# A change to a kernel

A Trainium2 kernel in raw Bass. Each change is traced through the code before it is run; then its result is given, and at the end why.

## The inputs

From the reference program:

~~~python
kernel_name = 'mk_seq_preln_d1_jaxref_r4_a9ee1f'
~~~

The reference program's inputs, by name, type and shape:

~~~text
L0_attn_x: float32 [2, 4096, 256]
L0_attn_Wq: float32 [256, 256]
L0_attn_Wk: float32 [256, 256]
L0_attn_Wv: float32 [256, 256]
L0_attn_Wo: float32 [256, 256]
L0_attn_lambda_q1: float32 [16]
L0_attn_lambda_k1: float32 [16]
L0_attn_lambda_q2: float32 [16]
L0_attn_lambda_k2: float32 [16]
L0_attn_ln_w: float32 [32]
L0_attn_ln_b: float32 [32]
L0_ffn_w_gate: float32 [256, 8]
L0_ffn_c_fc: float32 [8, 256, 768]
L0_ffn_c_proj: float32 [8, 384, 256]
~~~

## The kernel

This version passes the check below. Parts that the changes do not touch are left out, as marked.

~~~python
import math
import concourse.bass as bass
from concourse import mybir
from contextlib import ExitStack
P = 128
E = 256
H = 8
D = 16
DV = 2 * D
CAP = 1024
NEXP = 8
FF = 384
EPS_LN = 1e-5
EPS_RMS = 1e-8
LAMBDA_INIT = 0.8 - 0.6 * math.exp(-0.3 * 12)
SCORE_SCALE = 1.0 / D ** 0.25
COL_EXP, COL_W, COL_TOK, ROW = E, E + 2, E + 4, E + 8
OUT_OF_TABLE = float(1 << 20)
LN_EXP_SET = 6
# ... lines 20 to 28 stand in the diff
F32R = mybir.dt.float32r
BF16 = mybir.dt.bfloat16
I32 = mybir.dt.int32
U32 = mybir.dt.uint32
ALU = mybir.AluOpType
ACT = mybir.ActivationFunctionType
AX_X = mybir.AxisListType.X
def build_block(nc, x, wq, wk, wv, wo, lq1, lk1, lq2, lk2, ln_w, ln_b, w_gate, c_fc, c_proj, out):
    NTOK = x.shape[0] * x.shape[1]
    NT = NTOK // P
    NG = NT // GROUP
# ... lines 40 to 45 left out
    with ExitStack() as ctx:
# ... lines 47 to 50 left out
        def sem(name):
            return ctx.enter_context(nc.semaphore(name))
        two = range(2)
        ident = sb("ident", [P, P])
        tri = sb("tri", [P, P], BF16)
        ones = sb("ones", [P, P], BF16)
        eiota = sb("eiota", [P, NEXP])
        x_ring = sb("x_ring", [P, RING, XW])
        NHT = FF // P
        w1 = [sb(f"w1{b}", [P, 2, 2 * FF]) for b in two]
        w2 = [sb(f"w2{b}", [P, NHT, E]) for b in two]
        w1_hi, w1_lo = ([sb(f"w1_{part}{b}", [P, 2, 2 * FF], F32R) for b in two] for part in ("hi", "lo"))
        w2_hi, w2_lo = ([sb(f"w2_{part}{b}", [P, NHT, E], F32R) for b in two] for part in ("hi", "lo"))
        e_hit = [sb(f"e_hit{b}", [P, CB, 2]) for b in two]
        e_w2 = [sb(f"e_w2{b}", [P, CB, 2]) for b in two]
        e_w = [sb(f"e_w{b}", [P, CB]) for b in two]
        e_tok = [sb(f"e_tok{b}", [P, CB], I32) for b in two]
        with ExitStack() as first:
            def one(name, shape, dt=F32):
                return sb(name, shape, dt, first)
            def pair(name, shape, dt=F32):
                return [one(f"{name}{b}", shape, dt) for b in two]
            w_raw = one("w_raw", [P, 2, 3 * E + NEXP])
            wqkv = one("wqkv", [P, 2, 3 * E + AUX])
# ... lines 75 to 86 left out
            lam_in = one("lam_in", [P, 2, 2, D])
            lam_prod = one("lam_prod", [P, 2, D])
            lam_sum = one("lam_sum", [P, 2])
            lam_exp = one("lam_exp", [P, 2])
            neg_lam = one("neg_lam", [P, 1])
# ... lines 92 to 96 left out
            stat = one("stat", [P, RING, 2])
            stat_ln = one("stat_ln", [P, RING, 2])
            rstd = one("rstd", [P, RING, 2])
            rstd_sq = one("rstd_sq", [P, RING])
            neg_mr = one("neg_mr", [P, RING])
# ... lines 102 to 116 stand in the diff
            aT_ln = pair("aT_ln", [P, 2 * P])
            aT_rms = pair("aT_rms", [P, 2 * P])
# ... lines 119 to 135 stand in the diff
        silu = [sb(f"silu{b}", [P, CB * P]) for b in two]
        hidden = [sb(f"hidden{b}", [P, CB * P]) for b in two]
        y_sb = [sb(f"y_sb{b}", [P, CB, E]) for b in two]
        bank_t = pb("bank_t", [P, 4, P])
        bank_s = pb("bank_s", [P, 4, P])
        bank_qk = [pb(f"bank_qk{b}", [P, 2, E]) for b in two]
# ... lines 142 to 147 stand in the diff
                [bank_v[:, :], bank_a[0][:, :]]]
        p2_y = [bank_wo, bank_a[1]]
        x_loaded = [sem(f"x_loaded{c}") for c in range(4)]
        wqkv_loaded, w_loaded, wo_loaded = sem("wqkv_loaded"), sem("w_loaded"), sem("wo_loaded")
        consts, pool_chain = sem("consts"), sem("pool_chain")
        lam_chain, lam_ready, bias_chain = sem("lam_chain"), sem("lam_ready"), sem("bias_chain")
        filled = sem("filled")
        means_done, weights_centred, qk_means_used = sem("means_done"), sem("weights_centred"), sem("qk_means_used")
        wo_transposed, woT_copied, gate_folded, gate_copied, bias_done, bias_ready = (
            sem(n) for n in "wo_transposed woT_copied gate_folded gate_copied bias_done bias_ready".split())
        x_transposed, xT_copied, qk_done, v_done, k_copied, aux_copied, v_copied = (
# ... lines 159 to 168 stand in the diff
            sem(n) for n in "glog_ready gmax_ready gsub_ready gexp_done gsum_ready gtop_ready grec_ready gidx_ready".split())
        gweights_ready, gexperts_ready, gtokens_ready, ghot_ready, gmask_ready, gcount_ready, before_ready, pos_ready = (
            sem(n) for n in "gweights_ready gexperts_ready gtokens_ready ghot_ready gmask_ready gcount_ready before_ready pos_ready".split())
        over_ready, slot8_ready, sel_ready, slotf_ready, slot_ready = (
            sem(n) for n in "over_ready slot8_ready sel_ready slotf_ready slot_ready".split())
        scattered = [sem(f"scattered{r}") for r in range(ROWS)]
        x1_stored = sem("x1_stored")
        e_loaded = [sem(f"e_loaded{b}") for b in two]
        xe_loaded = [sem(f"xe_loaded{b}") for b in two]
        w_hi_ready, w_lo_ready = sem("w_hi_ready"), sem("w_lo_ready")
        hit_ready, wsel_ready, wts_ready, toks_ready = sem("hit_ready"), sem("wsel_ready"), sem("wts_ready"), sem("toks_ready")
        xe_transposed, x_hi_ready, x_lo_ready = (
            sem(n) for n in "xe_transposed x_hi_ready x_lo_ready".split())
        h_done, silu_done, gated, h_hi_ready, h_lo_ready = (
            sem(n) for n in "h_done silu_done gated h_hi_ready h_lo_ready".split())
        y_done = sem("y_done")
        y_scaled = sem("y_scaled")
        y_added = [sem(f"y_added{b}") for b in two]
        def past(eng, s, t, back=0, per=1):
            if isinstance(t, int):
                if t - back < 0:
                    return
            eng.wait_ge(s, (t - (back - 1)) * per)
        LAG_MAX = 16
        def row_free(eng, t, r):
            if isinstance(t, int) and t < ROWS:
# ... lines 195 to 199 left out
        def live(i, lag):
            return not isinstance(i, int) or 0 <= i - lag < NT
        def group_step(i, u, q, lag):
            if (u - lag) % GROUP or not live(i, lag):
                return None, None
            return q - lag // GROUP, ((u - lag) // GROUP) % 2
        def upto(eng, s, t, back=0):
            past(eng, s, min(t, NT - 1) if isinstance(t, int) else t, back)
# ... lines 208 to 217 left out
        def chunk_live(m, lag):
            return not isinstance(m, int) or 0 <= m - lag < CHUNKS
        def second_layer_after(m):
            return NHT - 1 if isinstance(m, int) and m == CHUNKS else 0
# ... lines 222 to 226 left out
        def _(sp):
# ... lines 228 to 233 left out
            for j, w in enumerate((wq, wk, wv)):
                sp.dma_start(w_raw[:, :, j * E:(j + 1) * E], w.rearrange("(k p) n -> p k n", p=P)).then_inc(wqkv_loaded, 16)
            sp.dma_start(w_raw[:, :, 3 * E:], w_gate.rearrange("(k p) n -> p k n", p=P)).then_inc(wqkv_loaded, 16)
            load_x(1)
            sp.dma_start(wo_aug[:, :, 0:E], wo.rearrange("(k p) n -> p k n", p=P)).then_inc(wo_loaded, 16)
            for i, v in enumerate((lq1, lk1, lq2, lk2)):
                sp.dma_start(lam_in[:, i // 2, i % 2, :], v.rearrange("(a d) -> a d", a=1).to_broadcast([P, D])).then_inc(w_loaded, 16)
# ... lines 241 to 245 left out
            sp.wait_ge(consts, 2)
# ... lines 247 to 252 left out
            for g in range(NG):
# ... lines 254 to 256 left out
                if g + RING // GROUP < NG:
# ... lines 258 to 263 left out
            def load_chunk(n, b):
# ... lines 265 to 269 left out
                s = src[n] if isinstance(n, int) else src[bass.ds(n, 1)].rearrange("n p b w -> (n p) b w")
# ... lines 271 to 286 left out
        def _(pool):
# ... lines 288 to 293 left out
            chain(pool.memset(ident[:, :], 0.0))
            pool.wait_ge(pool_chain, n)
            chain(pool.affine_select(out=ident[:, :], in_=ident[:, :], compare_op=ALU.not_equal, fill=1.0, base=0,
# ... lines 297 to 300 left out
            chain(pool.memset(wqkv[:, :, 3 * E + NEXP:], -1.0 / E))
            pool.wait_ge(pool_chain, n)
            pool.nop().then_inc(consts, 1)
# ... lines 304 to 313 left out
            for i, (t, step, base) in enumerate(((eiota, 1, 0), (elimit, CAP, CAP))):
# ... lines 315 to 320 left out
            chain(pool.memset(g_before[0][:, :], 0.0))
# ... lines 322 to 327 left out
            pool.nop().then_inc(consts, 1)
            def products(t, b):
                past(pool, w_ready, t)
                past(pool, v_copied, t)
                past(pool, a_summed, t, 2)
                pool.tensor_tensor(
                    v_prod[b][:, :, :].rearrange("p m (n e) -> p m n e", n=H),
                    w_att[b][:, :, :].rearrange("p n m -> p m n").unsqueeze(3).to_broadcast([P, H, H, DV]),
                    v_sb[b][:, :].rearrange("p (m e) -> p m e", m=H).unsqueeze(2).to_broadcast([P, H, H, DV]),
                    ALU.mult).then_inc(multiplied, 1)
            def row_waits(g):
                past(pool, slot_ready, g)
                past(pool, gweights_ready, g)
# ... lines 341 to 343 left out
                if isinstance(g, int) and g == 0:
                    pool.wait_ge(filled, 16 * (NEXP + 1))
            def scatter(r):
                gb, j = r // GROUP, r % GROUP
                for k in range(2):
                    pool.indirect_dma_start(
                        out=table, out_offset=bass.IndirectOffsetOnAxis(ap=g_slot[gb][:, j, k:k + 1], axis=0),
# ... lines 351 to 353 left out
            def step(i, u, q):
                if live(i, 0):
# ... lines 356 to 359 left out
                if live(i, SCATTER):
                    scatter((u - SCATTER) % ROWS)
            run_tiles(pool, step)
            def weights_low(e):
                for k, (w, hi, lo) in enumerate(((w1, w1_hi, w1_lo), (w2, w2_hi, w2_lo))):
# ... lines 365 to 368 left out
                    pool.tensor_tensor(lo[b][:, :, :].rearrange("p k n -> p (k n)"), w[b][:, :, :].rearrange("p k n -> p (k n)"),
                                       hi[b][:, :, :].rearrange("p k n -> p (k n)"), ALU.subtract).then_inc(w_lo_ready, 1)
            def add_chunk(n):
                past(pool, toks_ready, n)
                if n == 0:
                    pool.wait_ge(x1_stored, 16 * NG)
                if n % NCH == 0:
                    for b in two:
                        if n > 0:
                            pool.wait_ge(y_added[b], 16 * CB * (NCH // 2) * (n // NCH))
                for k in range(CB):
                    pool.wait_ge(y_scaled, n * CB + k + 1)
                    pool.indirect_dma_start(
                        out=out, out_offset=bass.IndirectOffsetOnAxis(ap=e_tok[n % 2][:, k:k + 1], axis=0),
                        in_=y_sb[n % 2][:, k, :], in_offset=None, compute_op=ALU.add,
# ... lines 384 to 389 left out
            for b in two:
                pool.wait_ge(y_added[b], 16 * CB * (NCH // 2) * NEXP)
        @block.scalar
        def _(act):
            act.add_instruction(mybir.InstLoadActFuncSet(name=nc.get_next_instruction_name(), ins=[], outs=[], act_func_set_id=LN_EXP_SET))
            act.wait_ge(consts, 1)
# ... lines 396 to 398 left out
            def copy_woT():
                act.wait_ge(wo_transposed, 1)
                nc.scalar.copy(woT[:, :, :].rearrange("p a b -> p (a b)"), bank_a[0][:, :]).then_inc(woT_copied, 1)
            def copy_gate():
                act.wait_ge(gate_folded, 1)
                nc.scalar.copy(wo_aug[:, :, E:], bank_a[1][:, 0:2 * AUX].rearrange("p (k c) -> p k c", k=2)).then_inc(gate_copied, 1)
            def copy_xT(t, b):
                past(act, x_transposed, t)
                past(act, v_done, t, 2)
                nc.scalar.copy(xT[b][:, :, :], bank_t[:, 0:2, :]).then_inc(xT_copied, 1)
            def copy_k(t, b):
                past(act, qk_done, t)
                past(act, qk_multiplied, t, 2)
                nc.scalar.activation(k_sb[b][:, :], bank_qk[b][:, 1, :], ACT.Copy, scale=SCORE_SCALE).then_inc(k_copied, 1)
            def copy_aux(t, u, g):
                past(act, v_done, t)
                past(act, glog_ready, g, RING // GROUP)
                nc.scalar.copy(x_ring[:, u, E:E + AUX], bank_v[:, E:E + AUX]).then_inc(aux_copied, 1)
# ... lines 417 to 424 left out
            def roots(i, s):
                if live(i, 2):
                    past(act, sq1_ready, i - 2)
                if live(i, 9):
                    past(act, sq2_ready, i - 9)
                nc.scalar.activation(stat_ln[:, s, :], stat[:, s, :], ACT.Ln, bias=eps_ln[:, :], scale=1.0 / E).then_inc(stat_log, 1)
                past(act, stat_log, i - 2)
                nc.scalar.activation(rstd_sq[:, s:s + 1], stat_ln[:, s, 0:1], ACT.Exp, scale=-1.0)
                nc.scalar.activation(rstd[:, s, :], stat_ln[:, s, :], ACT.Exp, scale=-0.5).then_inc(rstd_ready, 1)
            def copy_v(t, b, s):
# ... lines 435 to 444 stand in the diff
                nc.scalar.activation(probs[b][:, :, :], s_sub[b][:, :, :], ACT.Exp, scale=rstd_sq[:, s:s + 1]).then_inc(exp_done, 1)
            def square_a(t, b):
                past(act, a_summed, t)
                past(act, ms_done, t, 2)
                nc.scalar.activation(aT_sq[b][:, :], bank_a[b][:, 0:E], ACT.Square).then_inc(a_squared, 1)
# ... lines 450 to 463 left out
            def exp_gate(g, gb):
                past(act, gsub_ready, g)
                past(act, gidx_ready, g, 2)
                past(act, gsum_ready, g, 2)
                nc.scalar.activation(g_exp[gb][:, :, :], g_sub[gb][:, :, :], ACT.Exp).then_inc(gexp_done, 1)
            def step(i, u, q):
# ... lines 470 to 477 stand in the diff
                    copy_xT(i, u % 2)
                if live(i, 10):
                    normalise2(i - 10, (u - 10) % RING, (u - 10) % ROWS, (u - 2) % RING)
                if live(i, 2):
                    copy_aux(i - 2, (u - 2) % RING, q if u % GROUP >= 2 else q - 1)
                    squares1(i - 2, (u - 2) % RING, col)
                if live(i, 3):
                    exp_scores(i - 3, (u - 3) % 2, (u - 2) % RING)
                if live(i, 2) or live(i, 9):
                    roots(i, col)
                if live(i, 1):
                    copy_k(i - 1, (u - 1) % 2)
                if isinstance(i, int) and i == 1:
                    lambda_exps()
                if isinstance(i, int) and i == 3:
                    copy_woT()
                if isinstance(i, int) and i == 4:
                    copy_gate()
                if live(i, 2):
                    copy_v(i - 2, u % 2, col)
                if live(i, 6):
# ... lines 499 to 502 left out
                if live(i, 5):
                    square_a(i - 5, (u - 5) % 2)
            run_tiles(act, step)
            def weights_high(e, b):
# ... lines 507 to 509 left out
                nc.scalar.copy(w1_hi[b][:, :, :], w1[b][:, :, :]).then_inc(w_hi_ready, 1)
                past(act, y_done, e, 2, NCH * 2)
                nc.scalar.copy(w2_hi[b][:, :, :], w2[b][:, :, :]).then_inc(w_hi_ready, 1)
            def input_high(n, b):
                past(act, h_done, n, 2, NHT)
                past(act, x_lo_ready, n, 2, 2)
                for k in range(2):
                    act.wait_ge(xe_transposed, n * 2 + k + 1)
                    nc.scalar.copy(x_hi[b][:, k, :], p2_xT[k]).then_inc(x_hi_ready, 1)
# ... lines 519 to 522 left out
            def hidden_high(n, b, j, q):
# ... lines 524 to 527 left out
                nc.scalar.copy(h_hi[b][:, j, :], hidden[q][:, :]).then_inc(h_hi_ready, 1)
            def scale_output(n, b):
                act.wait_ge(wts_ready, n + 1)
                if not isinstance(n, int) or n >= 2:
# ... lines 532 to 552 left out
        def _(pe):
            pe.wait_ge(consts, 1)
            def weight_means():
                pe.wait_ge(wqkv_loaded, 16 * 4)
                for k in range(2):
                    last = nc.tensor.matmul(bank_qk[0][:, :, :].rearrange("p a e -> p (a e)"), mean_w[:, :], w_raw[:, k, 0:2 * E],
                                            start=(k == 0), stop=(k == 1))
                last.then_inc(means_done, 1)
                for k in range(2):
                    last = nc.tensor.matmul(bank_v[:, 0:E + NEXP], mean_w[:, :], w_raw[:, k, 2 * E:], start=(k == 0), stop=(k == 1))
                last.then_inc(means_done, 1)
            def transpose_wo():
                pe.wait_ge(wo_loaded, 16)
                for j in range(2):
                    for k in range(2):
                        last = nc.tensor.transpose(bank_a[0][:, j * E + k * P:j * E + (k + 1) * P], wo_aug[:, k, j * P:(j + 1) * P], ident[:, :])
                last.then_inc(wo_transposed, 1)
            def fold_gate():
                pe.wait_ge(woT_copied, 1)
                for k in range(2):
                    for j in range(2):
                        last = nc.tensor.matmul(bank_a[1][:, k * AUX:(k + 1) * AUX], woT[:, j, k * P:(k + 1) * P], wqkv[:, j, 3 * E:],
                                                start=(j == 0), stop=(j == 1))
                last.then_inc(gate_folded, 1)
            def bias_row():
                pe.wait_ge(gate_copied, 1)
                pe.wait_ge(lam_ready, 3)
                for k in range(2):
                    last = nc.tensor.matmul(bank_wo[:, 0:E + AUX], lnwb_s[:, 1:2].to_broadcast([P, P]), wo_aug[:, k, :],
                                            start=(k == 0), stop=(k == 1))
                last.then_inc(bias_done, 1)
            def transpose_x(t, u, g):
# ... lines 585 to 587 left out
                if g is not None:
                    past(pe, slot8_ready, g)
                for k in range(2):
                    last = nc.tensor.transpose(bank_t[:, k, :], x_ring[:, u, k * P:(k + 1) * P], ident[:, :])
# ... lines 592 to 598 stand in the diff
                    last = nc.tensor.matmul(bank_qk[b][:, :, :].rearrange("p a e -> p (a e)"), xT[b][:, k, :],
                                            wqkv[:, k, 0:2 * E], start=(k == 0), stop=(k == 1))
                last.then_inc(qk_done, 1)
            def project_v(t, b):
                past(pe, aux_copied, t, 1)
                past(pe, v_copied, t, 1)
                for k in range(2):
# ... lines 606 to 624 stand in the diff
                if isinstance(t, int) and t < 2:
                    pe.wait_ge((woT_copied, gate_copied)[t], 1)
                for m in range(H):
                    for k in range(2):
                        last = nc.tensor.matmul(bank_a[b][:, k * P:(k + 1) * P], v_prod[b][:, m, k * P:(k + 1) * P], ident[:, :],
                                                is_transpose=True, start=(m == 0 and k == 0), stop=(m == H - 1), skip_group_check=True)
# ... lines 631 to 634 left out
            def out_project(t, b):
                past(pe, an_ready, t)
                past(pe, x1_ready, t, 1)
                if isinstance(t, int) and t == 0:
# ... lines 639 to 642 left out
            def positions(g, gb, i):
                past(pe, gmask_ready, g)
                past(pe, before_ready, g, 1)
                upto(pe, xT_copied, i)
                nc.tensor.matmul(slots_ps, tri[:, :], g_mask[gb][:, :, :], start=True, stop=False)
                nc.tensor.matmul(slots_ps, ones[:, :], g_before[gb][:, :].unsqueeze(1).to_broadcast([P, GROUP, NEXP]),
                                 start=False, stop=False)
                for j in range(GROUP - 1):
                    after = GROUP - 1 - j
                    nc.tensor.matmul(slots_ps[:, j + 1:, :], ones[:, :],
                                     g_mask[gb][:, j, :].unsqueeze(1).to_broadcast([P, after, NEXP]), start=False, stop=False)
                nc.tensor.matmul(slots_ps, ones[0:1, :], ebase[:, :].unsqueeze(1).to_broadcast([1, GROUP, NEXP]),
                                 start=False, stop=True).then_inc(pos_ready, 1)
            POS = 14
# ... lines 657 to 674 stand in the diff
                    transpose_wo()
                if isinstance(i, int) and i == 3:
                    fold_gate()
                if isinstance(i, int) and i == 4:
                    bias_row()
                if live(i, 8):
                    out_project(i - 8, u % 2)
                g, gb = group_step(i, u, q, POS)
                if g is not None:
                    positions(g, gb, i)
# ... lines 685 to 691 stand in the diff
                    past(pe, x_lo_ready, n * 2 + k, 2)
                    for q in range(CB):
                        last = nc.tensor.transpose(p2_xT[k][:, q * P:(q + 1) * P], xe[b][:, q, k * P:(k + 1) * P], ident[:, :])
                    last.then_inc(xe_transposed, 1)
# ... lines 696 to 729 left out
                        second_layer(m - 2, b2, wb2)
            run_chunks(pe, chunk_step)
        @block.vector
        def _(dve):
# ... lines 734 to 749 stand in the diff
                                        ALU.subtract).then_inc(weights_centred, 1)
            def lambda_terms():
                dve.wait_ge(w_loaded, W_LOADS)
                nc.vector.tensor_tensor(lam_prod[:, :, :], lam_in[:, :, 0, :], lam_in[:, :, 1, :], ALU.mult).then_inc(lam_chain, 1)
                nc.vector.tensor_scalar(lnwb_s[:, 0:1], lnwb[:, 0:1], 1.0 - LAMBDA_INIT, None, ALU.mult).then_inc(lam_ready, 1)
                nc.vector.tensor_scalar(lnwb_s[:, 1:2], lnwb[:, 1:2], 1.0 - LAMBDA_INIT, None, ALU.mult).then_inc(lam_ready, 1)
                dve.wait_ge(lam_chain, 1)
                nc.vector.tensor_reduce(lam_sum[:, :], lam_prod[:, :, :], AX_X, ALU.add).then_inc(lam_chain, 1)
            def lambda_difference():
                dve.wait_ge(lam_ready, 3)
                nc.vector.tensor_tensor(neg_lam[:, :], lam_exp[:, 1:2], lam_exp[:, 0:1], ALU.subtract).then_inc(lam_chain, 1)
                dve.wait_ge(lam_chain, 3)
                nc.vector.tensor_scalar(neg_lam[:, :], neg_lam[:, :], LAMBDA_INIT, None, ALU.subtract).then_inc(lam_chain, 1)
                dve.wait_ge(lam_chain, 4)
            def bias_split():
# ... lines 765 to 770 left out
                dve.wait_ge(consts, 2)
# ... lines 772 to 774 left out
                after(nc.vector.tensor_tensor(bias_r[0][:, :], bias_f[:, :], bias_h[0][:, :], ALU.subtract))
                after(nc.vector.tensor_copy(bias_h[1][:, :], bias_r[0][:, :]))
                after(nc.vector.tensor_tensor(bias_r[1][:, :], bias_r[0][:, :], bias_h[1][:, :], ALU.subtract))
                after(nc.vector.tensor_copy(bias_h[2][:, :], bias_r[1][:, :]))
                after(nc.vector.tensor_scalar(bias_s[0][:, :], bias_h[0][:, :], ident[:, 0:1], None, ALU.mult))
                after(nc.vector.scalar_tensor_tensor(out=bias_s[1][:, :], in0=bias_h[1][:, :], scalar=ident[:, 1:2], in1=bias_s[0][:, :],
# ... lines 781 to 829 stand in the diff
                nc.vector.scalar_tensor_tensor(out=aT_n[b][:, :], in0=bank_a[b][:, 0:E], scalar=lnwb_s[:, 0:1], in1=aT_rms[b][:, :],
                                               op0=ALU.mult, op1=ALU.mult).then_inc(an_ready, 1)
            def attention_added(t, u):
                past(dve, wo_done, t)
                nc.vector.tensor_tensor(x_ring[:, u, 0:E + AUX], bank_wo[:, 0:E + AUX], x_ring[:, u, 0:E + AUX], ALU.add).then_inc(x1_ready, 1)
            def gate_logits(g, gb, u0):
                s0 = (u0 + 8) % RING
                past(dve, x1_ready, g, 0, GROUP)
                past(dve, rstd_ready, g * GROUP + GROUP - 1 + 7)
                nc.vector.tensor_tensor(g_log[gb][:, :, :], x_ring[:, u0:u0 + GROUP, E:E + NEXP],
                                        rstd[:, s0:s0 + GROUP, 1].unsqueeze(2).to_broadcast([P, GROUP, NEXP]),
# ... lines 841 to 850 stand in the diff
                nc.vector.tensor_reduce(g_sum[gb][:, :], g_exp[gb][:, :, :], AX_X, ALU.add).then_inc(gsum_ready, 1)
                for j in range(GROUP):
                    last = nc.vector.max(g_top[gb][:, j, :], g_exp[gb][:, j, :])
                last.then_inc(gtop_ready, 1)
# ... lines 855 to 861 stand in the diff
                last.then_inc(gidx_ready, 1)
            def row_weights(g, gb):
# ... lines 864 to 870 stand in the diff
                                      g_idx[gb][:, :, 0:2]).then_inc(gexperts_ready, 1)
            def row_tokens(g, gb):
                src = tok_all[:, g * GROUP:(g + 1) * GROUP] if isinstance(g, int) else tok_all[:, bass.ds(g * GROUP, GROUP)]
# ... lines 874 to 893 stand in the diff
                                        ALU.is_ge).then_inc(over_ready, 1)
            def slot_pushed(g, gb):
                past(dve, over_ready, g)
                nc.vector.scalar_tensor_tensor(out=g_slot8[gb][:, :, :], in0=g_over[gb][:, :, :], scalar=OUT_OF_TABLE,
# ... lines 898 to 911 stand in the diff
                gt, bt = group_step(i, u, q, TOPS)
                gh, bh = group_step(i, u, q, HOTS)
                gs, bs = group_step(i, u, q, SLOTS_AT)
                gc, bc = group_step(i, u, q, SELECTS)
                if isinstance(i, int) and i == 0:
                    centre_weights()
                    lambda_terms()
                if isinstance(i, int) and i == 2:
                    lambda_difference()
                if gc is not None:
                    slot_select(gc, bc)
                if gh is not None:
                    gate_indices(gh, bh)
                    row_weights(gh, bh)
                    row_tokens(gh, bh)
# ... lines 927 to 931 left out
                if live(i, 7):
# ... lines 933 to 943 left out
                if live(i, 2):
                    prob_difference(i - 2, u % 2)
                if live(i, 0):
                    score_products(i, u % 2)
                if live(i, 1):
                    score_max(i - 1, (u - 1) % 2)
                if live(i, 5):
                    scale_a(i - 5, (u - 5) % 2)
# ... lines 952 to 960 stand in the diff
                    gate_top(gt, bt)
                if ga is not None:
                    gate_logits(ga, ba, (u - LOGITS) % RING)
                if live(i, 1):
                    prob_reciprocal(i - 1, (u - 1) % 2)
                if gt is not None:
                    gate_reciprocal(gt, bt)
# ... lines 968 to 974 stand in the diff
            def slot_terms(n, b, e):
                dve.wait_ge(xe_loaded[b], (n - b) * 8 + 16)
                number = eiota[:, e:e + 1] if isinstance(e, int) else eiota[:, bass.ds(e, 1)]
                nc.vector.tensor_scalar(e_hit[b][:, :, :], xe[b][:, :, COL_EXP:COL_EXP + 2], number, None, ALU.is_equal).then_inc(hit_ready, 1)
                past(dve, hit_ready, n)
                nc.vector.tensor_tensor(e_w2[b][:, :, :], e_hit[b][:, :, :], xe[b][:, :, COL_W:COL_W + 2], ALU.mult).then_inc(wsel_ready, 1)
                past(dve, wsel_ready, n)
                past(dve, y_scaled, n, 2, CB)
                nc.vector.tensor_reduce(e_w[b][:, :], e_w2[b][:, :, :], AX_X, ALU.add).then_inc(wts_ready, 1)
                if not isinstance(n, int) or n >= 2:
                    dve.wait_ge(y_added[b], (n - b) * (8 * CB))
                nc.vector.tensor_copy(e_tok[b][:, :], xe[b][:, :, COL_TOK]).then_inc(toks_ready, 1)
            def input_low(n, b):
                for k in range(2):
                    past(dve, x_hi_ready, n * 2 + k)
                    nc.vector.tensor_tensor(x_lo[b][:, k, :], p2_xT[k], x_hi[b][:, k, :], ALU.subtract).then_inc(x_lo_ready, 1)
            def gate_hidden(n, j, q):
                past(dve, silu_done, n * NHT + j)
                past(dve, h_hi_ready, n * NHT + j, 2)
                nc.vector.tensor_tensor(hidden[q][:, :], silu[q][:, :], p2_h[q][1], ALU.mult).then_inc(gated, 1)
            def hidden_low(n, b, j, q):
                past(dve, h_hi_ready, n * NHT + j)
                nc.vector.tensor_tensor(h_lo[b][:, j, :], hidden[q][:, :], h_hi[b][:, j, :], ALU.subtract).then_inc(h_lo_ready, 1)
# ... lines 998 to 1029 left out
~~~

## The check

Each version is built for the chip and then run in the instruction-level simulator with its race detector on. The run must end, and the outputs must be finite and agree with the reference within bounds. A version can fail by a data race, a semaphore race, a deadlock, NaN or inf, wrong values, a read of memory that it has not written, or a refusal by the build. The simulator fills memory that was never written with NaN and refuses most reads of bytes that still belong to an earlier tile. The race detector takes semaphore waits and drains, with what follows from them, as order. Queue order serves between TensorE's matmuls and transposes, except in the row-tile case below; on another engine it does not order a compute instruction's write after an earlier compute instruction's read, whatever the distance. It also counts as data races, when nothing orders them, two engines on one PSUM bank and 32-partition quadrant, reads included; two matmuls from different row tiles of one tiling mode into one bank and quadrant; and two Pool instructions in which different Q7 cores both read or both write the same 16 partitions, the cores being counted from each operand's start partition. A wait on an engine's compute instruction covers its earlier compute instructions. Most reads of SBUF or PSUM bytes last written under another tensor's name are refused, padding included.

## Change 1, to the kernel above

~~~diff
--- before.py
+++ after.py
@@ -20,9 +20,6 @@
 GROUP = 4
 RING = 16
 ROWS = 8
-D_DVE = 12
-D_PE = D - D_DVE
-Q_DVE = H * 2 * D_DVE
 AUX = NEXP + 1
 XW = E + AUX + 1
 F32 = mybir.dt.float32
@@ -102,15 +99,12 @@
             sq_junk = one("sq_junk", [P, 2, E])
             xT = pair("xT", [P, 2, P])
             k_sb, v_sb = pair("k_sb", [P, E]), pair("v_sb", [P, E])
-            qk_dve = pair("qk_dve", [P, H * H * 2 * D_DVE])
-            qk_pe = pair("qk_pe", [P, D_PE, 2 * H * H])
-            s_part = pair("s_part", [P, 2 * H * H])
-            sT_sb = pair("sT_sb", [P, P])
+            qk_prod = pair("qk_prod", [P, H * H * 2 * D])
             s_max = pair("s_max", [P, 2 * H])
             s_sub = pair("s_sub", [P, 2 * H, H])
             probs = pair("probs", [P, 2 * H, H])
-            p_sum, p_rec = pair("p_sum", [P, 2 * H]), pair("p_rec", [P, 2 * H])
-            p_norm = pair("p_norm", [P, 2, H * H])
+            p_sum = pair("p_sum", [P, 2 * H])
+            p_second = pair("p_second", [P, H * H])
             w_att = pair("w_att", [P, H, H])
             v_prod = pair("v_prod", [P, H, H * DV])
             aT_sq = pair("aT_sq", [P, 2 * P])
@@ -119,17 +113,14 @@
             aT_n = pair("aT_n", [P, 2 * P])
             rows = one("rows", [P, ROWS, ROW])
             g_log = pair("g_log", [P, GROUP, NEXP])
-            g_max = pair("g_max", [P, GROUP])
             g_sub, g_exp = pair("g_sub", [P, GROUP, NEXP]), pair("g_exp", [P, GROUP, NEXP])
-            g_sum, g_rec = pair("g_sum", [P, GROUP]), pair("g_rec", [P, GROUP])
+            g_sum = pair("g_sum", [P, GROUP])
             g_top, g_idx = pair("g_top", [P, GROUP, 8]), pair("g_idx", [P, GROUP, 8], U32)
-            g_hot = pair("g_hot", [P, GROUP, 2, NEXP])
             g_mask = pair("g_mask", [P, GROUP, NEXP], BF16)
-            g_count = pair("g_count", [P, NEXP])
             g_before = pair("g_before", [P, NEXP], BF16)
             g_over, g_slot8 = pair("g_over", [P, GROUP, NEXP]), pair("g_slot8", [P, GROUP, NEXP])
             g_sel = pair("g_sel", [P, GROUP, 2, NEXP])
-            g_slotf, g_slot = pair("g_slotf", [P, GROUP, 2]), pair("g_slot", [P, GROUP, 2], I32)
+            g_slot = pair("g_slot", [P, GROUP, 2], I32)
         xe = [sb(f"xe{b}", [P, CB, ROW]) for b in two]
         x_hi, x_lo = ([sb(f"x_{part}{b}", [P, 2, CB * P], F32R) for b in two] for part in ("hi", "lo"))
         h_hi, h_lo = ([sb(f"h_{part}{b}", [P, NHT, CB * P], F32R) for b in two] for part in ("hi", "lo"))
@@ -142,6 +133,16 @@
         bank_v = pb("bank_v", [P, 2 * E])
         bank_a = [pb(f"bank_a{b}", [P, 2 * E]) for b in two]
         bank_wo = pb("bank_wo", [P, 2 * E])
+        in_s = bank_s[:, :, :].rearrange("p b q -> p (b q)")
+        scores = [in_s[:, b * P:(b + 1) * P] for b in two]
+        p_first = in_s[:, 2 * P:2 * P + H * H]
+        p_rec = in_s[:, 3 * P:3 * P + 2 * H]
+        g_hot = in_s[:, 400:464].rearrange("p (j k e) -> p j k e", k=2, e=NEXP)
+        eiota_ps = in_s[:, 464:464 + NEXP]
+        g_max = in_s[:, 472:472 + GROUP]
+        g_rec = in_s[:, 476:476 + GROUP]
+        g_count = in_s[:, 480:480 + NEXP]
+        g_slotf = in_s[:, 488:488 + 2 * GROUP].rearrange("p (j k) -> p j k", k=2)
         slots_ps = bank_t[:, 2, 0:GROUP * NEXP].rearrange("p (j e) -> p j e", e=NEXP)
         p2_xT = [bank_t[:, :, :].rearrange("p b q -> p (b q)"), bank_s[:, :, :].rearrange("p b q -> p (b q)")]
         p2_h = [[bank_qk[0][:, :, :].rearrange("p b q -> p (b q)"), bank_qk[1][:, :, :].rearrange("p b q -> p (b q)")],
@@ -159,10 +160,10 @@
             sem(n) for n in "x_transposed xT_copied qk_done v_done k_copied aux_copied v_copied".split())
         sq1_ready, sq2_ready, stat_log, rstd_ready, neg_mr_ready, xn2_ready = (
             sem(n) for n in "sq1_ready sq2_ready stat_log rstd_ready neg_mr_ready xn2_ready".split())
-        qk_pe_multiplied, qk_multiplied, part_ready, sT_done, sT_copied, scores_back = (
-            sem(n) for n in "qk_pe_multiplied qk_multiplied part_ready sT_done sT_copied scores_back".split())
-        smax_ready, ssub_ready, exp_done, psum_ready, prec_ready, pnorm_ready, w_ready, multiplied = (
-            sem(n) for n in "smax_ready ssub_ready exp_done psum_ready prec_ready pnorm_ready w_ready multiplied".split())
+        qk_multiplied, scores_ready, const_ready = (
+            sem(n) for n in "qk_multiplied scores_ready const_ready".split())
+        smax_ready, ssub_ready, exp_done, psum_ready, prec_ready, psecond_ready, pnorm_ready, w_ready, multiplied = (
+            sem(n) for n in "smax_ready ssub_ready exp_done psum_ready prec_ready psecond_ready pnorm_ready w_ready multiplied".split())
         a_summed, a_squared, ms_done, ms_log, rms_ready, an_ready, wo_done, x1_ready = (
             sem(n) for n in "a_summed a_squared ms_done ms_log rms_ready an_ready wo_done x1_ready".split())
         glog_ready, gmax_ready, gsub_ready, gexp_done, gsum_ready, gtop_ready, grec_ready, gidx_ready = (
@@ -435,10 +436,6 @@
                 past(act, rstd_ready, t)
                 past(act, multiplied, t, 2)
                 nc.scalar.activation(v_sb[b][:, :], bank_v[:, 0:E], ACT.Copy, scale=rstd[:, s, 0:1]).then_inc(v_copied, 1)
-            def copy_sT(t, b):
-                past(act, sT_done, t)
-                past(act, scores_back, t, 2)
-                nc.scalar.copy(sT_sb[b][:, :], bank_s[:, 0, :]).then_inc(sT_copied, 1)
             def exp_scores(t, b, s):
                 past(act, ssub_ready, t)
                 past(act, pnorm_ready, t, 2)
@@ -470,8 +467,6 @@
                 col = (u - 1) % RING
                 if live(i, 9):
                     squares2(i - 9, (u - 9) % RING, col)
-                if live(i, 3):
-                    copy_sT(i - 3, (u - 3) % 2)
                 if live(i, 7):
                     rms_a(i - 7, (u - 7) % 2)
                 if live(i, 0):
@@ -592,7 +587,7 @@
                 last.then_inc(x_transposed, 1)
             def project_qk(t, b):
                 if isinstance(t, int) and t == 0:
-                    pe.wait_ge(weights_centred, 9)
+                    pe.wait_ge(weights_centred, 2)
                 past(pe, xT_copied, t)
                 past(pe, qk_multiplied, t, 2)
                 for k in range(2):
@@ -606,19 +601,6 @@
                     last = nc.tensor.matmul(bank_v[:, 0:E + AUX], xT[b][:, k, :], wqkv[:, k, 2 * E:],
                                             start=(k == 0), stop=(k == 1))
                 last.then_inc(v_done, 1)
-            def sum_scores(t, b):
-                past(pe, qk_pe_multiplied, t)
-                past(pe, ssub_ready, t, 1)
-                for d in range(D_PE):
-                    nc.tensor.matmul(bank_s[:, 0, :], qk_pe[b][:, d, :], ident[:, :], is_transpose=True,
-                                     start=(d == 0), stop=False, skip_group_check=True)
-            def sum_scores_part(t, b):
-                past(pe, part_ready, t)
-                nc.tensor.matmul(bank_s[:, 0, :], s_part[b][:, :], ident[:, :], is_transpose=True,
-                                 start=False, stop=True, skip_group_check=True).then_inc(sT_done, 1)
-            def scores_to_tokens(t, b):
-                past(pe, sT_copied, t)
-                nc.tensor.transpose(bank_s[:, 1, :], sT_sb[b][:, :], ident[:, :]).then_inc(scores_back, 1)
             def sum_heads(t, b):
                 past(pe, multiplied, t)
                 past(pe, an_ready, t, 2)
@@ -657,18 +639,12 @@
             def step(i, u, q):
                 if live(i, 6):
                     sum_heads(i - 6, u % 2)
-                if live(i, 3):
-                    sum_scores(i - 3, (u - 3) % 2)
                 if live(i, 0):
                     transpose_x(i, u, group_step(i, u, q, POS + 1)[0])
                 if isinstance(i, int) and i == 0:
                     weight_means()
-                if live(i, 3):
-                    sum_scores_part(i - 3, (u - 3) % 2)
                 if live(i, 2):
                     project_v(i - 2, u % 2)
-                if live(i, 3):
-                    scores_to_tokens(i - 3, (u - 3) % 2)
                 if live(i, 1):
                     project_qk(i - 1, (u - 1) % 2)
                 if isinstance(i, int) and i == 2:
@@ -685,7 +661,7 @@
                 if live(i, 6):
                     mean_squares(i - 6, u % 2)
             run_tiles(pe, step)
-            pe.wait_ge(slot8_ready, NG)
+            pe.wait_ge(slot_ready, NG)
             def take_in(n, b):
                 pe.wait_ge(xe_loaded[b], (n - b) * 8 + 16)
                 for k in range(2):
@@ -734,16 +710,9 @@
             dve.wait_ge(consts, 1)
             def centre_weights():
                 dve.wait_ge(means_done, 1)
-                for j in range(2):
-                    for k in range(2):
-                        given = w_raw[:, k, j * E:(j + 1) * E].rearrange("p (s d) -> p s d", d=D)
-                        mean = bank_qk[0][:, j, :].rearrange("p (s d) -> p s d", d=D)
-                        nc.vector.tensor_tensor(wqkv[:, k, j * E:j * E + Q_DVE].rearrange("p (s d) -> p s d", d=D_DVE),
-                                                given[:, :, 0:D_DVE], mean[:, :, 0:D_DVE], ALU.subtract).then_inc(weights_centred, 1)
-                        nc.vector.tensor_tensor(wqkv[:, k, j * E + Q_DVE:(j + 1) * E].rearrange("p (d c n) -> p n c d", c=2, n=H),
-                                                given[:, :, D_DVE:].rearrange("p (n c) d -> p n c d", c=2),
-                                                mean[:, :, D_DVE:].rearrange("p (n c) d -> p n c d", c=2),
-                                                ALU.subtract).then_inc(weights_centred, 1)
+                nc.vector.tensor_tensor(wqkv[:, :, 0:2 * E], w_raw[:, :, 0:2 * E],
+                                        bank_qk[0][:, :, :].rearrange("p a e -> p (a e)").unsqueeze(1).to_broadcast([P, 2, 2 * E]),
+                                        ALU.subtract).then_inc(weights_centred, 1)
                 dve.wait_ge(means_done, 2)
                 nc.vector.tensor_tensor(wqkv[:, :, 2 * E:3 * E + NEXP], w_raw[:, :, 2 * E:],
                                         bank_v[:, 0:E + NEXP].unsqueeze(1).to_broadcast([P, 2, E + NEXP]),
@@ -781,49 +750,55 @@
                                                      op0=ALU.mult, op1=ALU.add))
                 nc.vector.scalar_tensor_tensor(out=bias_parts[:, :], in0=bias_h[2][:, :], scalar=ident[:, 2:3], in1=bias_s[1][:, :],
                                                op0=ALU.mult, op1=ALU.add).then_inc(bias_ready, 1)
+            def numbers_of_experts():
+                dve.wait_ge(consts, 2)
+                nc.vector.tensor_copy(eiota_ps, eiota[:, :]).then_inc(const_ready, 1)
             def score_products(t, b):
                 past(dve, k_copied, t)
-                past(dve, sT_done, t, 2)
-                q4 = bank_qk[b][:, 0, Q_DVE:].rearrange("p (f n) -> p f n", n=H).unsqueeze(3).to_broadcast([P, 2 * D_PE, H, H])
-                k4 = k_sb[b][:, Q_DVE:].rearrange("p (f m) -> p f m", m=H).unsqueeze(2).to_broadcast([P, 2 * D_PE, H, H])
-                nc.vector.tensor_tensor(qk_pe[b][:, :, :].rearrange("p d (c n m) -> p (d c) n m", c=2, n=H), q4, k4,
-                                        ALU.mult).then_inc(qk_pe_multiplied, 1)
-                past(dve, part_ready, t, 2)
-                q4 = bank_qk[b][:, 0, 0:Q_DVE].rearrange("p (n f) -> p n f", n=H).unsqueeze(2).to_broadcast([P, H, H, 2 * D_DVE])
-                k4 = k_sb[b][:, 0:Q_DVE].rearrange("p (m f) -> p m f", m=H).unsqueeze(1).to_broadcast([P, H, H, 2 * D_DVE])
-                nc.vector.tensor_tensor(qk_dve[b][:, :].rearrange("p (n m f) -> p n m f", n=H, m=H), q4, k4,
+                past(dve, scores_ready, t, 2)
+                q4 = bank_qk[b][:, 0, :].rearrange("p (n f) -> p n f", n=H).unsqueeze(2).to_broadcast([P, H, H, 2 * D])
+                k4 = k_sb[b][:, :].rearrange("p (m f) -> p m f", m=H).unsqueeze(1).to_broadcast([P, H, H, 2 * D])
+                nc.vector.tensor_tensor(qk_prod[b][:, :].rearrange("p (n m f) -> p n m f", n=H, m=H), q4, k4,
                                         ALU.mult).then_inc(qk_multiplied, 1)
-            def score_part(t, b):
+            def score_sum(t, b):
                 past(dve, qk_multiplied, t)
-                past(dve, sT_done, t, 2)
-                nc.vector.tensor_reduce(s_part[b][:, :].rearrange("p (c s) -> p s c", c=2),
-                                        qk_dve[b][:, :].rearrange("p (s c d) -> p s c d", c=2, d=D_DVE), AX_X,
-                                        ALU.add).then_inc(part_ready, 1)
+                past(dve, ssub_ready, t, 2)
+                nc.vector.tensor_reduce(scores[b].rearrange("p (c s) -> p s c", c=2),
+                                        qk_prod[b][:, :].rearrange("p (s c d) -> p s c d", c=2, d=D), AX_X,
+                                        ALU.add).then_inc(scores_ready, 1)
             def score_max(t, b):
-                past(dve, scores_back, t)
-                nc.vector.tensor_reduce(s_max[b][:, :], bank_s[:, 1, :].rearrange("p (s m) -> p s m", m=H),
+                past(dve, scores_ready, t)
+                nc.vector.tensor_reduce(s_max[b][:, :], scores[b].rearrange("p (s m) -> p s m", m=H),
                                         AX_X, ALU.max).then_inc(smax_ready, 1)
             def score_subtract(t, b):
                 past(dve, smax_ready, t)
                 past(dve, exp_done, t, 2)
-                nc.vector.tensor_tensor(s_sub[b][:, :, :], bank_s[:, 1, :].rearrange("p (s m) -> p s m", m=H),
+                nc.vector.tensor_tensor(s_sub[b][:, :, :], scores[b].rearrange("p (s m) -> p s m", m=H),
                                         s_max[b][:, :].unsqueeze(2).to_broadcast([P, 2 * H, H]), ALU.subtract).then_inc(ssub_ready, 1)
             def prob_sum(t, b):
                 past(dve, exp_done, t)
                 nc.vector.tensor_reduce(p_sum[b][:, :], probs[b][:, :, :], AX_X, ALU.add).then_inc(psum_ready, 1)
             def prob_reciprocal(t, b):
                 past(dve, psum_ready, t)
-                nc.vector.reciprocal(p_rec[b][:, :], p_sum[b][:, :]).then_inc(prec_ready, 1)
-            def prob_normalise(t, b):
+                past(dve, pnorm_ready, t, 1)
+                nc.vector.reciprocal(p_rec, p_sum[b][:, :]).then_inc(prec_ready, 1)
+            def prob_second(t, b):
                 past(dve, prec_ready, t)
-                nc.vector.tensor_tensor(p_norm[b][:, :, :].rearrange("p c (n m) -> p (c n) m", m=H), probs[b][:, :, :],
-                                        p_rec[b][:, :].unsqueeze(2).to_broadcast([P, 2 * H, H]), ALU.mult).then_inc(pnorm_ready, 1)
+                past(dve, w_ready, t, 1)
+                nc.vector.scalar_tensor_tensor(out=p_second[b][:, :].rearrange("p (n m) -> p n m", m=H), in0=probs[b][:, H:, :],
+                                               scalar=neg_lam[:, :], in1=p_rec[:, H:].unsqueeze(2).to_broadcast([P, H, H]),
+                                               op0=ALU.mult, op1=ALU.mult).then_inc(psecond_ready, 1)
+            def prob_first(t, b):
+                past(dve, prec_ready, t)
+                past(dve, w_ready, t, 1)
+                nc.vector.tensor_tensor(p_first.rearrange("p (n m) -> p n m", m=H), probs[b][:, 0:H, :],
+                                        p_rec[:, 0:H].unsqueeze(2).to_broadcast([P, H, H]), ALU.mult).then_inc(pnorm_ready, 1)
             def prob_difference(t, b):
                 past(dve, pnorm_ready, t)
+                past(dve, psecond_ready, t)
                 past(dve, multiplied, t, 2)
-                nc.vector.scalar_tensor_tensor(out=w_att[b][:, :, :].rearrange("p n m -> p (n m)"),
-                                               in0=p_norm[b][:, 1, :], scalar=neg_lam[:, :], in1=p_norm[b][:, 0, :],
-                                               op0=ALU.mult, op1=ALU.add).then_inc(w_ready, 1)
+                nc.vector.tensor_tensor(w_att[b][:, :, :].rearrange("p n m -> p (n m)"), p_first, p_second[b][:, :],
+                                        ALU.add).then_inc(w_ready, 1)
             def scale_a(t, b):
                 past(dve, rms_ready, t)
                 past(dve, wo_done, t, 2)
@@ -841,10 +816,10 @@
                                         ALU.mult).then_inc(glog_ready, 1)
             def gate_max(g, gb):
                 past(dve, glog_ready, g)
-                nc.vector.tensor_reduce(g_max[gb][:, :], g_log[gb][:, :, :], AX_X, ALU.max).then_inc(gmax_ready, 1)
+                nc.vector.tensor_reduce(g_max, g_log[gb][:, :, :], AX_X, ALU.max).then_inc(gmax_ready, 1)
             def gate_subtract(g, gb):
                 past(dve, gmax_ready, g)
-                nc.vector.tensor_tensor(g_sub[gb][:, :, :], g_log[gb][:, :, :], g_max[gb][:, :].unsqueeze(2).to_broadcast([P, GROUP, NEXP]),
+                nc.vector.tensor_tensor(g_sub[gb][:, :, :], g_log[gb][:, :, :], g_max.unsqueeze(2).to_broadcast([P, GROUP, NEXP]),
                                         ALU.subtract).then_inc(gsub_ready, 1)
             def gate_top(g, gb):
                 past(dve, gexp_done, g)
@@ -855,7 +830,7 @@
             def gate_reciprocal(g, gb):
                 past(dve, gsum_ready, g)
                 past(dve, gtop_ready, g)
-                nc.vector.reciprocal(g_rec[gb][:, :], g_sum[gb][:, :]).then_inc(grec_ready, 1)
+                nc.vector.reciprocal(g_rec, g_sum[gb][:, :]).then_inc(grec_ready, 1)
             def gate_indices(g, gb):
                 for j in range(GROUP):
                     last = nc.vector.max_index(g_idx[gb][:, j, :], g_top[gb][:, j, :], g_exp[gb][:, j, :])
@@ -864,7 +839,7 @@
                 past(dve, grec_ready, g)
                 past(dve, xn2_ready, g, 0, GROUP)
                 nc.vector.tensor_tensor(rows[:, gb * GROUP:(gb + 1) * GROUP, COL_W:COL_W + 2], g_top[gb][:, :, 0:2],
-                                        g_rec[gb][:, :].unsqueeze(2).to_broadcast([P, GROUP, 2]), ALU.mult).then_inc(gweights_ready, 1)
+                                        g_rec.unsqueeze(2).to_broadcast([P, GROUP, 2]), ALU.mult).then_inc(gweights_ready, 1)
             def row_experts(g, gb):
                 past(dve, gidx_ready, g)
                 nc.vector.tensor_copy(rows[:, gb * GROUP:(gb + 1) * GROUP, COL_EXP:COL_EXP + 2],
@@ -874,20 +849,22 @@
                 nc.vector.tensor_copy(rows[:, gb * GROUP:(gb + 1) * GROUP, COL_TOK], src).then_inc(gtokens_ready, 1)
             def expert_hot(g, gb):
                 past(dve, gexperts_ready, g)
+                past(dve, sel_ready, g, 1)
+                dve.wait_ge(const_ready, 1)
                 nc.vector.tensor_tensor(
-                    g_hot[gb][:, :, :, :],
+                    g_hot,
                     rows[:, gb * GROUP:(gb + 1) * GROUP, COL_EXP:COL_EXP + 2].unsqueeze(3).to_broadcast([P, GROUP, 2, NEXP]),
-                    eiota[:, :].unsqueeze(1).unsqueeze(1).to_broadcast([P, GROUP, 2, NEXP]), ALU.is_equal).then_inc(ghot_ready, 1)
+                    eiota_ps.unsqueeze(1).unsqueeze(1).to_broadcast([P, GROUP, 2, NEXP]), ALU.is_equal).then_inc(ghot_ready, 1)
             def expert_mask(g, gb):
                 past(dve, ghot_ready, g)
-                nc.vector.tensor_tensor(g_mask[gb][:, :, :], g_hot[gb][:, :, 0, :], g_hot[gb][:, :, 1, :], ALU.add).then_inc(gmask_ready, 1)
+                nc.vector.tensor_reduce(g_mask[gb][:, :, :], g_hot.rearrange("p j k e -> p j e k"), AX_X, ALU.add).then_inc(gmask_ready, 1)
             def expert_count(g, gb):
                 past(dve, gmask_ready, g)
-                nc.vector.tensor_reduce(g_count[gb][:, :], g_mask[gb][:, :, :].rearrange("p j e -> p e j"), AX_X, ALU.add).then_inc(gcount_ready, 1)
+                nc.vector.tensor_reduce(g_count, g_mask[gb][:, :, :].rearrange("p j e -> p e j"), AX_X, ALU.add).then_inc(gcount_ready, 1)
             def expert_before(g, gb):
                 past(dve, gcount_ready, g)
                 past(dve, pos_ready, g, 1)
-                nc.vector.tensor_tensor(g_before[1 - gb][:, :], g_before[gb][:, :], g_count[gb][:, :], ALU.add).then_inc(before_ready, 1)
+                nc.vector.tensor_tensor(g_before[1 - gb][:, :], g_before[gb][:, :], g_count, ALU.add).then_inc(before_ready, 1)
             def slot_over(g, gb):
                 past(dve, pos_ready, g)
                 nc.vector.tensor_tensor(g_over[gb][:, :, :], slots_ps, elimit[:, :].unsqueeze(1).to_broadcast([P, GROUP, NEXP]),
@@ -898,14 +875,14 @@
                                                in1=slots_ps, op0=ALU.mult, op1=ALU.add).then_inc(slot8_ready, 1)
             def slot_select(g, gb):
                 past(dve, slot8_ready, g)
-                nc.vector.tensor_tensor(g_sel[gb][:, :, :, :], g_hot[gb][:, :, :, :],
+                nc.vector.tensor_tensor(g_sel[gb][:, :, :, :], g_hot,
                                         g_slot8[gb][:, :, :].unsqueeze(2).to_broadcast([P, GROUP, 2, NEXP]), ALU.mult).then_inc(sel_ready, 1)
             def slot_sum(g, gb):
                 past(dve, sel_ready, g)
-                nc.vector.tensor_reduce(g_slotf[gb][:, :, :], g_sel[gb][:, :, :, :], AX_X, ALU.add).then_inc(slotf_ready, 1)
+                nc.vector.tensor_reduce(g_slotf, g_sel[gb][:, :, :, :], AX_X, ALU.add).then_inc(slotf_ready, 1)
             def slot_integer(g, gb):
                 past(dve, slotf_ready, g)
-                nc.vector.tensor_copy(g_slot[gb][:, :, :], g_slotf[gb][:, :, :]).then_inc(slot_ready, 1)
+                nc.vector.tensor_copy(g_slot[gb][:, :, :], g_slotf).then_inc(slot_ready, 1)
             LOGITS, TOPS, HOTS, SLOTS_AT, SELECTS = 10, 11, 12, 13, 14
             def step(i, u, q):
                 ga, ba = group_step(i, u, q, LOGITS)
@@ -952,9 +929,10 @@
                 if live(i, 1):
                     score_subtract(i - 1, (u - 1) % 2)
                 if live(i, 0):
-                    score_part(i, u % 2)
+                    score_sum(i, u % 2)
                 if isinstance(i, int) and i == 4:
                     bias_split()
+                    numbers_of_experts()
                 if live(i, 1):
                     prob_sum(i - 1, (u - 1) % 2)
                 if gt is not None:
@@ -968,7 +946,8 @@
                 if ga is not None:
                     gate_max(ga, ba)
                 if live(i, 1):
-                    prob_normalise(i - 1, (u - 1) % 2)
+                    prob_second(i - 1, (u - 1) % 2)
+                    prob_first(i - 1, (u - 1) % 2)
                 if ga is not None:
                     gate_subtract(ga, ba)
             run_tiles(dve, step)
~~~

### Trace

1. The hunks, in order:
 - Constants: D_DVE, D_PE and Q_DVE go.
 - Buffers: qk_prod replaces qk_dve, qk_pe, s_part and sT_sb. p_second is new. p_rec, p_norm, g_max, g_rec, g_hot, g_count and g_slotf leave SBUF.
 - Views of bank_s: scores, p_first, p_rec, g_hot, eiota_ps, g_max, g_rec, g_count, g_slotf.
 - Semaphores: scores_ready, const_ready and psecond_ready are new; six PE-path ones go.
 - ACT: copy_sT is removed.
 - PE: weights_centred is awaited at 2; sum_scores, its part and scores_to_tokens are removed; the phase end waits for slot_ready.
 - DVE: one centring op, score_sum, the split prob_second and prob_first, an add in prob_difference, PSUM operands in the gate, numbers_of_experts at i == 4, and new step calls.

2. Columns of bank_s (512 fp32): scores 0-255, p_first 256-319, p_rec 384-399, g_hot 400-463 (4*2*8 = 64), eiota_ps 464-471, g_max 472-475, g_rec 476-479, g_count 480-487, g_slotf 488-495. They are disjoint and fit the 2 KiB bank. All are fp32, which satisfies the 4-byte write rule.

3. Does a second engine touch bank_s in phase 1? The PE and ACT users were removed together, and Pool reads only g_slot and SBUF. In phase 2 PE transposes into p2_xT[1], which is bank_s. `pe.wait_ge(slot_ready, NG)` covers slot_integer of the last group, the reader of g_slotf, and the DVE instructions before it. Its group step 14 lies behind score step 1, so those bank_s accesses are covered too.

4. Does a DVE instruction take two PSUM tensors? The Trainium skill's PSUM page says the second would read as zeros. score_products takes bank_qk with k_sb; score_subtract takes scores with s_max; prob_first takes probs with p_rec; prob_difference takes p_first with p_second; expert_hot takes rows with eiota_ps; slot_select takes g_hot with g_slot8. Each has one. expert_mask became a reduce over k and has a single input.

5. Centring: wqkv[:, :, 0:512] = w_raw minus bank_qk[0] as 512 columns broadcast over k, shape [P, 2, 512]. There is one increment, then the V one, so the total is 2 and project_qk's wait matches. Columns stay in (n c d) order. q4 splits into n = 8, f = 32, and products fill 8*8*32 = 2048 elements, the size of qk_prod. score_sum views them as s = 64, c = 2, d = 16, reduces d to [P, 64, 2], and writes (c s). score_max sees 16 rows of 8. The layout is sound.

6. Score reuse: score_products(t) waits scores_ready for t-2 before rewriting qk_prod[b]. score_sum(t) waits ssub_ready for t-2; that wait covers both readers of scores[b], since score_max precedes score_subtract. For t = 2 the values are 1 and 1. For t = 9 they are 8 and 8. Both increments were issued in earlier steps.

7. Probability reuse: at step i the order is prob_difference(i-2), then prob_reciprocal(i-1), prob_second(i-1), prob_first(i-1). The reciprocal waits pnorm_ready for t-1, which covers both readers of p_rec. p_first and p_second wait w_ready for t-1; at t = 5 that is value 5, issued earlier in the same step. exp_scores waits pnorm_ready for t-2, and prob_second, issued before prob_first, is covered by it. No cycle appears here.

8. Gate reuse: expert_hot waits sel_ready for g-1 before it rewrites the single g_hot. expert_mask wrote g_mask before that, and slot8_ready behind slot_select rests on pos_ready and gmask_ready. At g = 1, hot is at group step 12 and select(0) at step 14, which is 2 beyond hot(0) and 2 before hot(1), so sel_ready reaches 1 in time. g_max is rewritten after gate_subtract(g-1), whose finish reaches DVE through gexp_done in gate_top. g_rec is rewritten a group later; row_weights(g-1) is followed by the gweights chain, partly in lines left out. g_slotf is rewritten after slot_integer(g-1), whose ordering also touches lines left out.

9. eiota_ps is written at i == 4 after consts reaches 2, and expert_hot first runs at step 12 or later with const_ready at 1. This name is written before its read.

10. The bf16 result of the reduce in expert_mask holds 0 or 1, exact in value. Whether the builder objects to adding into BF16 is not settled by the printed lines, and the Trainium skill does not say. This stays a risk at build.

11. Who writes neg_lam before the moved read? Previously prob_difference(i-2) read it first at i = 2. Now prob_second has `scalar=neg_lam[:, :]` and is called under `if live(i, 1)` as prob_second(i - 1). At i = 1, live(1, 1) tests 0 <= 0 < NT and is true, so prob_second(0) runs in step 1.

12. The writer is lambda_difference, called under `if isinstance(i, int) and i == 2`, an unchanged line. Its subtract fills neg_lam, then LAMBDA_INIT is subtracted in place. Step 0 has only lambda_terms, which writes lam_prod, lnwb_s and lam_sum. No other printed line writes neg_lam.

13. Could a wait hold prob_second(0) back? It has `past(dve, prec_ready, t)`, value 1, from the reciprocal of the same step, and `past(dve, w_ready, t, 1)`, which returns at once because 0 - 1 < 0. Neither refers to lam_chain. DVE issues the read a whole step before the write, so no schedule makes the value present. neg_lam[:, 0:1] is a [P, 1] tensor not written by then, so it still holds the NaN fill.

14. The same pair is also an unordered write after read: at i = 2 lambda_difference waits only lam_ready 3, then lam_chain 3 between its own writes. The wait for lam_ready 3, the only one ahead of the first write, does not follow prob_second(0). The queue alone gives no order there. This accompanies the early read and comes later in time.

15. Ranking: the read of neg_lam in step 1 is certain on every schedule and is met before the racing write in step 2 and before any output. The bf16 reduce is a lesser possibility at build. The forecast is a failure by reading neg_lam before anything wrote it.

Verdict before the run: it reads memory that it has not written, or goes out of bounds (chance of passing: 4 in 100).

### Result

The version was refused by the build.

~~~text
ValueError: Not accumulating in float32! This might be a precision bug. Fix or silence `with nc.allow_low_precision(reason=...):`
  line 953, in _: run_tiles(dve, step)
  line 200, in run_tiles: step(i, i % RING, i // GROUP)
  line 918, in step: expert_mask(gh, bh)
  line 860, in expert_mask: nc.vector.tensor_reduce(g_mask[gb][:, :, :], g_hot.rearrange("p j k e -> p j e k"), AX_X, ALU.add).then_inc(gmask_ready, 1)
~~~

## Trying a fix

Step 10 names this build risk: line 860 in `expert_mask` add-reduces into BF16 `g_mask`. An fp32 reduce followed by a cast supplies the sum, and keeps one PSUM input. Steps 11 to 14 hold the independent `neg_lam` fault, mended by computing it in step 1.

~~~diff
--- before.py
+++ after.py
@@ -143,4 +143,5 @@
         g_rec = in_s[:, 476:476 + GROUP]
         g_count = in_s[:, 480:480 + NEXP]
+        g_mask_sum = in_s[:, 320:320 + GROUP * NEXP].rearrange("p (j e) -> p j e", e=NEXP)
         g_slotf = in_s[:, 488:488 + 2 * GROUP].rearrange("p (j k) -> p j k", k=2)
         slots_ps = bank_t[:, 2, 0:GROUP * NEXP].rearrange("p (j e) -> p j e", e=NEXP)
@@ -161,6 +162,6 @@
         sq1_ready, sq2_ready, stat_log, rstd_ready, neg_mr_ready, xn2_ready = (
             sem(n) for n in "sq1_ready sq2_ready stat_log rstd_ready neg_mr_ready xn2_ready".split())
-        qk_multiplied, scores_ready, const_ready = (
-            sem(n) for n in "qk_multiplied scores_ready const_ready".split())
+        qk_multiplied, scores_ready, const_ready, gmask_summed = (
+            sem(n) for n in "qk_multiplied scores_ready const_ready gmask_summed".split())
         smax_ready, ssub_ready, exp_done, psum_ready, prec_ready, psecond_ready, pnorm_ready, w_ready, multiplied = (
             sem(n) for n in "smax_ready ssub_ready exp_done psum_ready prec_ready psecond_ready pnorm_ready w_ready multiplied".split())
@@ -858,5 +859,7 @@
             def expert_mask(g, gb):
                 past(dve, ghot_ready, g)
-                nc.vector.tensor_reduce(g_mask[gb][:, :, :], g_hot.rearrange("p j k e -> p j e k"), AX_X, ALU.add).then_inc(gmask_ready, 1)
+                nc.vector.tensor_reduce(g_mask_sum, g_hot.rearrange("p j k e -> p j e k"), AX_X, ALU.add).then_inc(gmask_summed, 1)
+                past(dve, gmask_summed, g)
+                nc.vector.tensor_copy(g_mask[gb][:, :, :], g_mask_sum).then_inc(gmask_ready, 1)
             def expert_count(g, gb):
                 past(dve, gmask_ready, g)
@@ -894,5 +897,5 @@
                     centre_weights()
                     lambda_terms()
-                if isinstance(i, int) and i == 2:
+                if isinstance(i, int) and i == 1:
                     lambda_difference()
                 if gc is not None:
~~~

The add now ends in fp32, and a copy makes the BF16 mask. Columns 320 to 351 lie between `p_first` and `p_rec`; `gmask_summed` orders the copy, and the wait in `expert_count` orders reuse. `lambda_difference` precedes `prob_second(0)`, and `lambda_exps` in ACT step 1 likely needs only DVE step 0. The extra semaphore and left-out waits leave some risk; another hidden fault in so large a change weighs more. Chance of passing: 80 in 100.

The patched version passed the check.

The run confirms that the add reduction with its fp32 output builds and that the two repairs together pass; the patched version was not run on a chip. The patch cures the fault for the check. It costs one DVE copy in each group, one semaphore and 32 columns of `bank_s`, and DVE waits for `lam_ready` a step earlier. The `neg_lam` repair was not tested alone, and what `lambda_exps` waits for was guessed from left-out lines.

## Why change 1 failed

An add reduction is refused by the build when its output is not float32, unless low precision is allowed explicitly; the rule comes from the message. Before the change the mask was a `tensor_tensor` add of two slices of `g_hot` into the same bf16 tile, and that stood in the passing kernel. The neighbouring `expert_count` reduces into fp32. The second fault, which no run showed, falls under another rule: a tile must be written before its first read. It was protected while `prob_difference(i - 2)` was the first reader.

On a chip. The build refuses this version, so no program exists and nothing reaches a chip.

The trace in hindsight. Step 10 reached the very line and left it as "a risk at build", and step 15 ranked it as "a lesser possibility". Missing was the comparison of operations: the change turns a `tensor_tensor` add into a `tensor_reduce` with `ALU.add` while `g_mask` stays `BF16`, so the passing kernel gave no evidence for the new form. A refusal at build also precedes any simulator finding, so even a certain early read could not come first.

Steps 11 to 14 name a second fault, `prob_second(0)` reading `neg_lam` in step 1 before `lambda_difference` at `i == 2`. The code supports it, but no run showed it. The patched version calls `lambda_difference` at `i == 1`, ahead of the read, and its `dve.wait_ge(lam_chain, 4)` covers the write.

Step 1 miscounts: five semaphores of the PE path go (`qk_pe_multiplied`, `part_ready`, `sT_done`, `sT_copied`, `scores_back`), not six, since `qk_multiplied` stays. This has no bearing on the failure.

To carry over. When a change brings in an add reduction, here in place of an elementwise add, check the dtype of its output tile against the builder's float32 accumulation check, and rank a build refusal ahead of any fault that only a run could show.
